# A change to a kernel

A Trainium2 kernel in raw Bass. Each change is traced through the code before it is run; then its result is given, and at the end why.

## The inputs

From the reference program:

~~~python
kernel_name = 'mk_xattn_ffn_d1_seqx_r4_9196b7'
~~~

The reference program's inputs, by name, type and shape:

~~~text
x: float32 [4, 512, 512]
ctx_1024: float32 [4, 512, 256]
L0_xattn_in_proj_w: float32 [512, 256]
L0_xattn_conv_w: float32 [512, 1, 4]
L0_xattn_conv_b: float32 [512]
L0_xattn_x_proj_w: float32 [48, 512]
L0_xattn_dt_proj_w: float32 [512, 16]
L0_xattn_dt_proj_b: float32 [512]
L0_xattn_A_log: float32 [512, 16]
L0_xattn_D: float32 [512]
L0_ffn_gate_w: float32 [16, 512]
L0_ffn_w_gate_up: float32 [16, 512, 704]
L0_ffn_w_down: float32 [16, 352, 512]
L0_ffn_shared_gate_up: float32 [512, 1408]
L0_ffn_shared_down: float32 [704, 512]
~~~

## The kernel

This version passes the check below. Parts that the changes do not touch are left out, as marked.

~~~python
import concourse.bass as bass
from concourse import mybir
from contextlib import ExitStack
F32 = mybir.dt.float32
I32 = mybir.dt.int32
U32 = mybir.dt.uint32
F32R = mybir.dt.float32r
ALU = mybir.AluOpType
ACT = mybir.ActivationFunctionType
AX = mybir.AxisListType
P = 128
B, L = 4, 512
DM, H = 256, 512
DT, NE = H // P, 16
NS, RK = 16, 16
NX = RK + 1 + 2 * NS
I = 352
IT = [(0, 128), (128, 128), (256, 96)]
KH = H // P
T = B * L
NT = T // P
TB = L // P
K = 2
UNITS = T * K // P + NE - 1
SPARE = 2 * P
EPS = 1e-5
GRP = 4
NG = NS // GRP
STEPS = DT * NS
RING_H, RING_G, RING_P = 3, 6, 2
POOL_N = (1, 5, 9, 13)
DVE_N = tuple(n for n in range(NS) if n not in POOL_N)
ORDER = (0, 2, 3, 1, 4, 6, 7, 5, 8, 10, 11, 9, 12, 14, 15, 13)
NV, NP = len(DVE_N), len(POOL_N)
SKIP_AT, DU_AT = 8, 2
EXPS_AT, SOFT_AT, LOGS_AT, GAP_AT, CLEAR_AT = (3, 4, 5, 6), (5, 6, 7, 8), 8, (10, 11, 12, 13), 10
RSTD_AFTER = 1
BEYOND = 2240
SWISH_AFTER = 1
SPLIT = 10
PE_AT = (1, 1, 2, 4, 4, 4, 4, 5, 5, 5, 6, 8, 8, 8, 8, 9, 10)
LATE_AT = (0, 0, 0, 0, 1, 2, 3, 4, 5, 6, 6, 6, 6, 6, 6, 6, 6)
XN_TURN_AT = (12, 9)
GATE_AT, HT_AT, XN_AT, XNT_AT = 9, 4, (14, 10), (15, 15)
TAKE_AT, LOGITS_AT, GATED_AT, HIDDEN_AT, STATS_AT, ADD_AT = 2, 5, 4, (12, 15), (8, 1), 15
def last_in_bank(k):
    if k >= RING_H:
        return k - RING_H
    return max(m for m in range(STEPS) if m % RING_H == k) - STEPS
def by_vector(n):
    return sum(m < n for m in DVE_N)
def by_pool(n):
    return sum(m < n for m in POOL_N)
def program(nc, x, ctxT, inT, convw, convb, xpT, dtT, dtb, alog, dskip, gateT, wgu, wdn, sgu, sdn, out):
    bc_d = nc.dram_tensor("bc_scratch", [B, 2 * NS, L], F32, kind="Internal").ap()
    u_d = nc.dram_tensor("u_scratch", [B, P, DT, L], F32, kind="Internal").ap()
    dt_d = nc.dram_tensor("dt_scratch", [B, P, DT, L], F32, kind="Internal").ap()
    sz_d = nc.dram_tensor("silu_z_scratch", [B, P, DT, L], F32, kind="Internal").ap()
    x1_d = nc.dram_tensor("x1_scratch", [T, H], F32, kind="Internal").ap()
    xn_d = nc.dram_tensor("xn_scratch", [T + SPARE, H], F32, kind="Internal").ap()
    def batch_rows(t, b):
        return t[bass.ds(b * L, L), :].rearrange("(t p) h -> p t h", p=P)
    with ExitStack() as stack:
        def sb(name, shape, dt=F32):
            return stack.enter_context(nc.sbuf_tensor(name, shape, dt))
        def sem(name):
            return stack.enter_context(nc.semaphore(name))
        bank = [stack.enter_context(nc.psum_tensor(f"bank{i}", [P, 512], F32)) for i in range(8)]
        XIN, XDB, DTP = bank[0:2], bank[2], bank[4:8]
        SZT = ((bank[3], bank[3], bank[2], bank[3]), (bank[3], bank[2], bank[3], bank[2]))
        HS, Y, GU, YO, TP = bank[0:3], bank[3], bank[4:6], bank[6], bank[7]
        G, U = GU
        LG = YO[:, 0:NE]
        RANK, TOT, TABLE = bank[0], bank[3], bank[7]
        TX, TH, ROUNDED = bank[3], bank[7], bank[0:3]
# ... lines 76 to 90 left out
        halves = sb("halves", [P, TB])
        pre = ExitStack()
        def psb(name, shape, dt=F32):
            return pre.enter_context(nc.sbuf_tensor(name, shape, dt))
        p_in = psb("p_in", [P, 2, H])
        p_ctx = [psb("p_ctx0", [P, 2, L])]
        p_acc = psb("p_acc", [P, DT, L])
        p_u = psb("p_u", [P, DT, L])
        p_sz = psb("p_sz", [P, TB, H])
        p_x = [psb("p_x0", [P, TB, H])]
# ... lines 101 to 103 left out
        p_e = psb("p_e", [P, DT, L])
# ... lines 105 to 108 left out
        p_mv = psb("p_mv", [P, TB, 2])
        p_ve = psb("p_ve", [P, TB])
        p_rs = psb("p_rs", [P, TB])
# ... lines 112 to 116 left out
        dbu = scan.enter_context(nc.sbuf_tensor("dbu", [P, NS, L], F32))
        gs = scan.enter_context(nc.sbuf_tensor("gs", [P, RING_G, L], F32))
# ... lines 119 to 133 left out
        f_nm = sb("f_nm", [P, TB])
# ... lines 135 to 141 left out
        def msb(name, shape, dt=F32):
            return slots.enter_context(nc.sbuf_tensor(name, shape, dt))
# ... lines 144 to 153 left out
        e_gu1 = raw.enter_context(nc.sbuf_tensor("e_gu1", [P, KH, 2 * I], F32))
# ... lines 155 to 192 left out
        bcs = both.enter_context(nc.sbuf_tensor("bcs", [P, 2, NS, L], F32))
# ... lines 194 to 208 left out
        names = """in_loaded conv_loaded const_loaded weights_loaded ctx_loaded z0_loaded z1_loaded consts_made tables_made
# ... lines 210 to 217 left out
            trash_stored rt_max rt_exp rt_mask rt_rank rt_oh rt_table tables_ready
            gu0_loaded gu1_loaded gate_split gu_split dn_loaded dn_split rounded_done lo_done xT_split e_taken hT_split gidx_ready w_copied
            gx0_loaded gx1_loaded ex_ready exT_copied eg_ready eu_ready esg_ready eh_ready ehT_ready ehT_copied
            ey_ready ey_taken scattered tstat_done route_step idx_step waits_passed""".split()
        s = {n: sem(n) for n in names}
        (in_loaded, conv_loaded, const_loaded, weights_loaded, ctx_loaded, z0_loaded, z1_loaded, consts_made, tables_made,
         xin_ready, acc_ready, conv_done, u_ready, u_stored, xd_ready, xd_copied, bc_stored,
# ... lines 225 to 246 left out
        at = names.index("ex_ready")
        (ex_ready, exT_copied, eg_ready, eu_ready, esg_ready, eh_ready, ehT_ready, ehT_copied,
         ey_ready, ey_taken, scattered, tstat_done, route_step, idx_step, waits_passed) = [s[n] for n in names[at:at + 15]]
        block = stack.enter_context(nc.Block())
        def held(eng):
            eng.sem_inc(waits_passed)
        def from_one(eng, count):
            eng.sem_inc(count, 1)
        def wait(eng, sem_, count):
            if count > 0:
                eng.wait_ge(sem_, count)
        @block.sync
        def _(sp):
            for count in (out_stored, xn0_stored, xn1_stored):
                from_one(sp, count)
            def load_ctx(b):
                wait(sp, xin_ready, (b - 1) * DT)
                sp.dma_start(p_ctx[b % 2][:], ctxT[b:b + 1].rearrange("a (t p) l -> p (a t) l", p=P)).then_inc(ctx_loaded, 16)
            def load_x(b):
                wait(sp, z_turned, (b - 1) * TB)
                sp.dma_start(p_x[b % 2][:], batch_rows(x, b)).then_inc(z_loaded[b % 2], 16)
            def dt_store(b):
                sp.wait_ge(dt_ready, b * DT + DT)
                sp.dma_start(dt_d[b:b + 1].rearrange("a p t l -> p (a t) l"), p_dt[:]).then_inc(dt_stored, 16)
            def sz_store(b):
                sp.wait_ge(sz_ready, b * TB + TB)
                sp.dma_start(sz_d[b:b + 1].rearrange("a p t l -> p (a t) l"), p_sz[:]).then_inc(sz_stored, 16)
            def u_store(b):
                sp.wait_ge(u_ready, b * DT + DT)
                sp.dma_start(u_d[b:b + 1].rearrange("a p t l -> p (a t) l"), p_u[:]).then_inc(u_stored, 16)
            def bc_store(b):
                sp.wait_ge(xd_copied, b + 1)
                sp.dma_start(bc_d[b:b + 1].rearrange("a n l -> (a n) l"), p_xd[RK + 1:NX, :]).then_inc(bc_stored, 16)
            def load_bc(b, g, which):
                dst, row, done = ((Bs, 0, b_loaded), (Cs, NS, c_loaded))[which]
                src = bc_d[bass.ds(b, 1), row + g * GRP:row + (g + 1) * GRP, :].rearrange("a n l -> a (n l)")
                sp.dma_start(dst[:, g * GRP:(g + 1) * GRP, :].rearrange("p n l -> p (n l)"),
                             src.to_broadcast([P, GRP * L])).then_inc(done[g], 16)
            def load_dtu(b, q):
                par = q % 2
                sp.dma_start(m_dt[:, par, :], dt_d[bass.ds(b, 1), :, q, :].rearrange("a p l -> p (a l)")).then_inc(d_loaded[par], 16)
                sp.dma_start(m_u[:, par, :], u_d[bass.ds(b, 1), :, q, :].rearrange("a p l -> p (a l)")).then_inc(u_loaded[par], 16)
            def load_xsz(b, q):
                par = q % 2
                sp.dma_start(m_x[:, par], batch_rows(x, b)[:, :, q * P:(q + 1) * P]).then_inc(x_loaded[par], 16)
                sp.dma_start(m_szT[:, par, :], sz_d[bass.ds(b, 1), :, q, :].rearrange("a p l -> p (a l)")).then_inc(s_loaded[par], 16)
            for dst, src in ((c_conv[:], convw), (c_convb[:], convb)):
                sp.dma_start(dst, src).then_inc(conv_loaded, 16)
            sp.dma_start(p_in[:], inT.rearrange("(t p) n -> p t n", p=P)).then_inc(in_loaded, 16)
            load_ctx(0)
            sp.dma_start(p_x[0][:], batch_rows(x, 0)).then_inc(z_loaded[0], 16)
            xp_rows = xpT.rearrange("(t p) n -> p t n", p=P)
            for dst, src in ((p_xp[:, :, 0:RK], xp_rows[:, :, 0:RK]), (p_xp[:, :, RK + 1:NX], xp_rows[:, :, RK:RK + 2 * NS]),
# ... lines 300 to 303 left out
            load_ctx(1)
            sp.dma_start(p_x[1][:], batch_rows(x, 1)).then_inc(z_loaded[1], 16)
            sp.wait_ge(ctx_loaded, 32)
            load_ctx(2)
# ... lines 308 to 320 left out
            load_bc(0, 1, 0)
            load_bc(0, 2, 0)
            u_store(2)
            dt_store(1)
            bc_store(2)
            sz_store(2)
            load_bc(0, 3, 0)
            load_bc(0, 0, 1)
            load_dtu(0, 0)
            load_dtu(0, 1)
            load_bc(0, 1, 1)
            dt_store(2)
            sz_store(3)
            u_store(3)
            sp.wait_ge(z_turned, B * TB)
            sp.wait_ge(sz_stored, 16)
            load_xsz(0, 0)
# ... lines 338 to 349 left out
            def xt_load(j, jb):
                sp.wait_ge(x1_stored, jb * 16 * DT + 16 * DT)
                sp.dma_start(xt[:, j[1], :], x1_d[bass.ds(j[0] * P, P), :]).then_inc(xt_loaded[j[1]], 16)
            def xn_store(j):
                sp.wait_ge(xn_ready, j[0] + 1)
                sp.dma_start(xn_d[bass.ds(j[0] * P + SPARE, P), :], f_xn[:, j[1] % 2, :]).then_inc(xn_stored[j[1] % 2], 16)
            def out_store(f):
                sp.wait_ge(down_added, 1 + f[0] + 1)
                sp.dma_start(out[bass.ds(f[0] * P, P), :], xt[:, (f[1] + 2) % 4, :]).then_inc(out_stored, 16)
            def slot(b, q, rows, last=False):
                i = b * DT + q
                later = not (isinstance(b, int) and b == 0 and q == 0)
                more = later and not (last and q == DT - 1)
                nb, nq = (b, q + 1) if q < DT - 1 else (b + 1, 0)
                new_bc = q == DT - 1 and not last
                j = ((b - 1) * DT + q, q)
                if more:
                    sp.wait_ge(exp_done, i * NS)
                    sp.wait_ge(w_ready, i)
                    sp.wait_ge(du_ready, i)
                    held(sp)
                    load_dtu(nb, nq)
                if new_bc:
                    for g in range(NG):
                        sp.wait_ge(dbu_ready, i * NG + g + 1)
                        load_bc(b + 1, g, 0)
                if later:
                    x1_store(*((b, q - 1) if q else (b - 1, DT - 1)), i - 1)
                if more:
                    sp.wait_ge(x1_stored, i * 16)
                    held(sp)
                    load_xsz(nb, nq)
                if rows:
                    sp.wait_ge(out_stored, 1 + j[0] * 16)
                    held(sp)
                    if q == 0:
                        xt_load(j, b - 1)
                    if q < TB - 1:
                        xt_load((j[0] + 1, q + 1), b - 1)
                if new_bc:
                    for g in range(NG):
                        sp.wait_ge(g_ready, i * NV + by_vector(g * GRP + GRP))
                        sp.wait_ge(gp_ready, i * NP + by_pool(g * GRP + GRP))
                        load_bc(b + 1, g, 1)
                        if rows and g == 2:
                            out_store(j)
                            xn_store(j)
                elif rows:
                    out_store(j)
                    xn_store(j)
# ... lines 400 to 414 left out
            def load_gu(e, ring):
                sp.dma_start(e_gu[ring][:], wgu[bass.ds(e, 1)].rearrange("a (t p) n -> p (a t) n", p=P)).then_inc(gu_loaded[ring], 16)
            def load_dn(e):
                sp.dma_start(e_dn[:, 0:2, :], wdn[bass.ds(e, 1), 0:2 * P, :].rearrange("a (t p) n -> p (a t) n", p=P)).then_inc(dn_loaded, 16)
                sp.dma_start(e_dn[0:IT[2][1], 2, :], wdn[bass.ds(e, 1), 2 * P:I, :].rearrange("a p n -> (a p) n")).then_inc(dn_loaded, 16)
            x1_store(B - 1, DT - 1, B * DT - 1)
            first = NT - TB
            sp.wait_ge(out_stored, 1 + first * 16)
            for q in range(2):
                xt_load((first + q, q), B - 1)
            sp.wait_ge(ymm_done, B * STEPS)
            load_gu(0, 0)
            load_dn(0)
            out_store((first, 0))
            sp.wait_ge(out_stored, 1 + (first + 1) * 16)
            xt_load((first + 2, 2), B - 1)
            xn_store((first, 0))
            out_store((first + 1, 1))
            sp.wait_ge(out_stored, 1 + (first + 2) * 16)
            xt_load((NT - 1, TB - 1), B - 1)
            for q in range(1, TB):
                xn_store((first + q, q))
            for f in range(first + 2, NT + 1):
                out_store((f, f % TB))
# ... lines 439 to 456 left out
        def _(pe):
            mm = nc.tensor.matmul
            for count in (xnT_ready, hT_ready, down_ready, eu_ready, ey_ready):
                from_one(pe, count)
            pe.wait_ge(in_loaded, 16)
            def x_in(b, q):
                if q == 0:
                    pe.wait_ge(ctx_loaded, b * 16 + 16)
                wait(pe, conv_done, b * DT + q - 1)
                for t in range(2):
                    last = mm(XIN[q % 2][:], p_in[:, t, q * P:(q + 1) * P], p_ctx[b % 2][:, t, :], start=t == 0, stop=t == 1)
                last.then_inc(xin_ready, 1)
            def z_turn(b, q):
                pe.wait_ge(z_norm, b * TB + q + 1)
                final = b == B - 1
                if q == 0:
                    wait(pe, sz_ready, b * TB)
                elif q == (1 if final else 2):
                    pe.wait_ge(xd_copied, b + (not final))
                else:
                    pe.wait_ge(sz_ready, b * TB + ((0, 1, 0, 2), (0, 0, 1, 2))[final][q])
                for t in range(TB):
                    last = nc.tensor.transpose(SZT[final][q][:, t * P:(t + 1) * P], p_x[b % 2][:, q, t * P:(t + 1) * P], ident[:])
                last.then_inc(z_turned, 1)
            def x_dbl(b):
                wait(pe, sz_ready, b * TB + TB * (b == B - 1))
                for q in range(DT):
                    pe.wait_ge(u_ready, b * DT + q + 1)
                    last = mm(XDB[0:NX, :], p_xp[:, q, :], p_u[:, q, :], start=q == 0, stop=q == DT - 1)
                last.then_inc(xd_ready, 1)
            def dt_in(b, q):
                pe.wait_ge(xd_copied, b + 1)
                wait(pe, dt_ready, (b - 1) * DT + q + 1)
                mm(DTP[q][:], p_dtw[:, q * P:(q + 1) * P], p_xd[0:RK + 1, :], start=True, stop=True).then_inc(dtp_ready, 1)
            for q in range(DT):
                x_in(0, q)
            x_in(1, 0)
            x_in(1, 1)
            pe.wait_ge(consts_made, 7)
            pe.wait_ge(const_loaded, 16 * 7)
            for b in range(B - 1):
                z_turn(b, 0)
                x_dbl(b)
                z_turn(b, 1)
                x_in(b + 1, 2)
                dt_in(b, 0)
                z_turn(b, 2)
                z_turn(b, 3)
                dt_in(b, 1)
                x_in(b + 1, 3)
                dt_in(b, 2)
                dt_in(b, 3)
                if b < B - 2:
                    x_in(b + 2, 0)
                    x_in(b + 2, 1)
            for q in range(TB):
                z_turn(B - 1, q)
            x_dbl(B - 1)
            for q in range(DT):
                dt_in(B - 1, q)
            def add_turned(tile, first, final):
                for t in range(TB):
                    last = mm(Y[:, t * P:(t + 1) * P], tile[:, t * P:(t + 1) * P], ident[:], is_transpose=True,
# ... lines 520 to 587 left out
            def slot(b, q, rows):
                i = b * DT + q
                late, early = [], []
                if rows:
                    f = ((b - 1) * DT + q, q)
                    late = shared(f, f[0] + 1, residual=True)[SPLIT:]
                    early = shared((f[0] + 1, (q + 1) % TB), f[0] + 1)[:SPLIT]
                elif q == DT - 1:
                    early = shared((0, 0), 0)[:SPLIT]
                if rows:
                    router(f, f[0], f[0])
                for piece in early[0:PE_AT[0]] + late[0:LATE_AT[0]]:
                    piece()
                for n in range(NS):
                    y_sum(b, q, n)
                    for piece in early[PE_AT[n]:PE_AT[n + 1]] + late[LATE_AT[n]:LATE_AT[n + 1]]:
                        piece()
                    if rows and n == XN_TURN_AT[q > 0]:
                        xn_turn(f, i)
# ... lines 607 to 615 left out
            def whole(f, routed):
                for piece in shared(f, routed):
                    piece()
# ... lines 619 to 647 left out
            def expert_of(k):
                e = pe.value_load(t_expi[0:1, bass.ds(k, 1)], min_val=0, max_val=NE - 1)
                return e, e % 2
# ... lines 651 to 714 left out
        def _(act):
# ... lines 716 to 719 left out
            def conv_first(b, q):
                act.wait_ge(xin_ready, b * DT + q + 1)
                f(p_acc[:, q, :], XIN[q % 2][:], ACT.Identity, scale=c_conv[:, q, 3:4], bias=c_convb[:, q:q + 1]).then_inc(acc_ready, 1)
            def conv_again(b, q):
                act.wait_ge(u_ready, (b - 1) * DT + q + 1)
                conv_first(b, q)
            def silu_u(b):
                wait(act, u_stored, b * 16)
                for q in range(DT):
                    act.wait_ge(conv_done, b * DT + q + 1)
                    f(p_u[:, q, :], p_acc[:, q, :], ACT.Silu).then_inc(u_ready, 1)
            def silu_z(b, q):
                if q == 0:
                    wait(act, sz_stored, b * 16)
                act.wait_ge(z_turned, b * TB + q + 1)
                f(p_sz[:, q, :], SZT[b == B - 1][q][:], ACT.Silu).then_inc(sz_ready, 1)
            def xd_copy(b):
                act.wait_ge(xd_ready, b + 1)
                wait(act, bc_stored, b * 16)
                f(p_xd[:], XDB[0:NX, :], ACT.Identity, bias=ident[0:NX, RK:RK + 1]).then_inc(xd_copied, 1)
            def exps(b, q):
                act.wait_ge(dtp_ready, b * DT + q + 1)
                wait(act, gap_ready, (b - 1) * DT + q + 1)
                f(p_e[:, q, :], DTP[q][:], ACT.Abs).then_inc(abs_done, 1)
                act.wait_ge(abs_done, b * DT + q + 1)
                f(p_e[:, q, :], p_e[:, q, :], ACT.Exp, scale=-1.0).then_inc(e_ready, 1)
            def logs(b):
                for q in range(DT):
                    act.wait_ge(wm_ready, b * DT + q + 1)
                    f(p_e[:, q, :], DTP[q][:], ACT.Ln, bias=1.0).then_inc(ln_ready, 1)
            for q in range(DT):
                conv_first(0, q)
            for b in range(B - 1):
                silu_u(b)
                conv_again(b + 1, 0)
                conv_again(b + 1, 1)
                silu_z(b, 0)
                xd_copy(b)
                silu_z(b, 1)
                conv_again(b + 1, 2)
                silu_z(b, 2)
                silu_z(b, 3)
                if b == 0:
                    act.wait_ge(const_loaded, 16 * 7)
                    f(c_a[:], c_alog[:], ACT.Exp).then_inc(a_exp, 1)
                exps(b, 0)
                conv_again(b + 1, 3)
                for q in range(1, DT):
                    exps(b, q)
                logs(b)
            for q in range(TB):
                silu_z(B - 1, q)
            silu_u(B - 1)
            act.wait_ge(a_ready, 1)
            def decay(b, q, n):
                k = q * NS + n
                if not (isinstance(b, int) and b == 0 and k < RING_H):
                    m = last_in_bank(k)
                    if m % NS in POOL_N:
                        act.wait_ge(scan_done, b * STEPS + m + 1)
                    else:
                        act.wait_ge(g_ready, (b * DT + m // NS) * NV + by_vector(m % NS) + 1)
                if isinstance(b, int) and b == 0 and k == 2:
                    act.wait_ge(xd_copied, B)
                if n == 0:
                    act.wait_ge(d_loaded[q % 2], b * 32 + (q // 2) * 16 + 16)
                f(HS[k % RING_H][:], m_dt[:, q % 2, :], ACT.Exp, scale=c_a[:, q, n:n + 1]).then_inc(exp_done, 1)
# ... lines 787 to 792 left out
            def gate(fx, c):
                act.wait_ge(gate_ready, 2 * fx[0] + c + 1)
                act.wait_ge(h_ready, 1 + 2 * fx[0])
                f(f_sg[:, c, :], GU[c][:, 0:I], ACT.Tanh, scale=0.5)
                f(f_g[:, c, :], GU[c][:, 0:I], ACT.Copy, scale=0.5).then_inc(sg_ready, 1)
                act.wait_ge(sg_ready, 2 * fx[0] + c + 1)
                f(f_sg[:, c, :], f_sg[:, c, :], ACT.Identity, bias=1.0).then_inc(raised, 1)
            def hT_copy(fx, c):
                act.wait_ge(hT_ready, 1 + 2 * fx[0] + c + 1)
                act.wait_ge(down_ready, 1 + fx[0])
                f(f_hT[:, c, 0:2, :], GU[c][:, 0:2 * P].rearrange("p (t j) -> p t j", t=2), ACT.Copy)
                f(f_hT[0:96, c, 2, :], GU[c][0:96, 2 * P:3 * P], ACT.Copy).then_inc(hT_copied, 1)
            def xn(j, stored):
                act.wait_ge(norm_ready, j[0] + 1)
                act.wait_ge(xn_stored[j[1] % 2], 1 + stored)
                act.wait_ge(xnT_ready, 1 + j[0] - (isinstance(j[0], int) and j[0] > 0))
                f(f_xn[:, j[1] % 2, :], xt[:, j[1], :], ACT.Identity, scale=f_rs[:, j[1]:j[1] + 1], bias=f_nm[:, j[1]:j[1] + 1]).then_inc(xn_ready, 1)
# ... lines 810 to 813 left out
            def lg_copy(fx):
                act.wait_ge(lg_ready, fx[0] + 1)
                f(logits[:, bass.ds(fx[0], 1), :].rearrange("p a e -> p (a e)"), LG, ACT.Copy).then_inc(lg_copied, 1)
            def row_out(fx):
                act.wait_ge(down_ready, 1 + fx[0] + 1)
                f(xt[:, (fx[1] + 2) % 4, :], YO[:], ACT.Copy).then_inc(down_added, 1)
            def slot(b, q, rows):
                j = ((b - 1) * DT + q, q)
                first = isinstance(b, int) and b == 0 and q == 0
                for n in range(NS):
                    decay(b, q, n)
                    if first and n == 1:
                        xd_copy(B - 1)
                    if first and n in EXPS_AT:
                        exps(B - 1, EXPS_AT.index(n))
                    if first and n == LOGS_AT:
                        logs(B - 1)
                    if rows and n == ADD_AT:
                        row_out(j)
                    if rows and n == LOGITS_AT:
                        lg_copy(j)
                    if n == DU_AT:
                        skip(b, q)
                    if rows and n == HT_AT:
                        hT_copy(j, 0)
                        hT_copy(j, 1)
                    if n == GATE_AT:
                        for c in range(2):
                            if rows:
                                gate((j[0] + 1, (q + 1) % TB), c)
                            elif q == DT - 1:
                                gate((0, 0), c)
                    if rows and n == XN_AT[q > 0]:
                        xn(j, ((b - 1) * 2 + q // 2) * 16)
                    if rows and n == XNT_AT[q > 0]:
                        xnT_copy(j, j[0])
# ... lines 850 to 863 left out
            def xn_of(q):
                xn((first + q, q), ((first + q) // 2) * 16)
            def xnT_of(q):
                xnT_copy((first + q, q), first + q - 1)
# ... lines 868 to 939 left out
        def _(pool):
# ... lines 941 to 950 left out
            g.affine_select(out=upper[:], in_=upper[:], compare_op=ALU.is_gt, fill=0.0, base=0,
                            pattern=[[1, P]], channel_multiplier=-1).then_inc(consts_made, 1)
            g.iota(iota_row[:], [[1, P]], base=0, channel_multiplier=0, allow_small_or_imprecise_dtypes=True).then_inc(consts_made, 1)
            g.iota(part[:], [[0, 1]], base=0, channel_multiplier=1, allow_small_or_imprecise_dtypes=True).then_inc(tables_made, 1)
            pool.wait_ge(consts_made, 7)
            def normalise(b):
                pool.wait_ge(z_var, b + 1)
                g.tensor_tensor(p_rs[:], p_ve[:], halves[:], ALU.pow).then_inc(z_rstd, 1)
                pool.wait_ge(z_rstd, b + 1)
                for q in range(TB):
                    row = p_x[b % 2][:, q, :]
                    g.tensor_scalar(row, row, p_mv[:, q, 0:1], p_rs[:, q:q + 1], ALU.subtract, ALU.mult).then_inc(z_norm, 1)
            for b in range(B):
                normalise(b)
            def slot(b, q, rows):
                i = b * DT + q
                pool.wait_ge(u_loaded[q % 2], b * 32 + (q // 2) * 16 + 16)
                pool.wait_ge(d_loaded[q % 2], b * 32 + (q // 2) * 16 + 16)
                if not (isinstance(i, int) and i == 0):
                    pool.wait_ge(dbu_ready, i * NG)
                g.tensor_tensor(m_w[:, 0, :], m_u[:, q % 2, :], m_dt[:, q % 2, :], ALU.mult).then_inc(w_ready, 1)
                pool.wait_ge(w_ready, i + 1)
                for gr in range(NG):
                    if isinstance(i, int) and i == 0:
                        for done, count in (((xin_ready, B * DT),), ((u_ready, B * DT),), ((u_stored, 16 * B), (xd_ready, B)), ((sz_stored, 16 * B),))[gr]:
                            pool.wait_ge(done, count)
                    else:
                        times_c(*((b, q - 1) if q else (b - 1, DT - 1)), POOL_N[gr])
                    pool.wait_ge(b_loaded[gr], b * 16 + 16)
                    if not (isinstance(b, int) and i == 0):
                        pool.wait_ge(scan_done, (i - 1) * NS + gr * GRP + GRP)
                    part_ = dbu[:, gr * GRP:(gr + 1) * GRP, :]
                    w = m_w[:, 0:1, :].to_broadcast([P, GRP, L])
                    g.tensor_tensor(part_, Bs[:, gr * GRP:(gr + 1) * GRP, :], w, ALU.mult).then_inc(dbu_ready, 1)
                    if rows and gr == SWISH_AFTER:
                        swish(((b - 1) * DT + q, q))
                    if rows and q == 1 and gr == RSTD_AFTER:
                        rstd(((b - 1) * DT, 0))
                if rows and q:
                    rstd(((b - 1) * DT + q, q))
# ... lines 991 to 1075 left out
        def _(dve):
# ... lines 1077 to 1080 left out
            def z_stats(b):
                dve.wait_ge(z_loaded[b % 2], b // 2 * 16 + 16)
                for t in range(TB):
                    last = v.bn_stats(p_st[:, t, :], p_x[b % 2][:, t, :])
                last.then_inc(zstat_done, 1)
                dve.wait_ge(zstat_done, b * 2 + 1)
                wait(dve, z_norm, b * TB)
                for t in range(TB):
                    last = v.bn_aggr(p_mv[:, t, :], p_st[:, t, :])
                last.then_inc(zstat_done, 1)
                dve.wait_ge(zstat_done, b * 2 + 2)
                v.tensor_scalar(p_ve[:], p_mv[:, :, 0:2][:, :, 1], EPS, None, ALU.add).then_inc(z_var, 1)
            def taps(b, q):
                dve.wait_ge(acc_ready, b * DT + q + 1)
                for back in range(1, 4):
                    if back > 1:
                        dve.wait_ge(tap_done, (b * DT + q) * 2 + back - 1)
                    a = p_acc[:, q, back:L]
                    ins = v.scalar_tensor_tensor(a, XIN[q % 2][:, 0:L - back], c_conv[:, q, 3 - back:4 - back], a, ALU.mult, ALU.add)
                    ins.then_inc(tap_done if back < 3 else conv_done, 1)
            def soft(b, q):
                dve.wait_ge(e_ready, b * DT + q + 1)
                wait(dve, dt_stored, b * 16)
                v.scalar_tensor_tensor(p_dt[:, q, :], DTP[q][:], 0.0, p_e[:, q, :], ALU.max, ALU.add).then_inc(sum_ready, 1)
                dve.wait_ge(sum_ready, b * DT + q + 1)
                v.tensor_scalar(DTP[q][:], p_e[:, q, :], 1.0, 1.0, ALU.add, ALU.subtract).then_inc(wm_ready, 1)
            def gap(b, q):
                dve.wait_ge(ln_ready, b * DT + q + 1)
                v.tensor_tensor(DTP[q][:], p_e[:, q, :], DTP[q][:], ALU.subtract).then_inc(gap_ready, 1)
            def total(b, q):
                dve.wait_ge(gap_ready, b * DT + q + 1)
                v.scalar_tensor_tensor(p_dt[:, q, :], DTP[q][:], 0.0, p_dt[:, q, :], ALU.min, ALU.add).then_inc(dt_ready, 1)
            taps(0, 0)
            taps(0, 1)
            z_stats(0)
            taps(0, 2)
            taps(0, 3)
            z_stats(1)
            for b in range(B - 1):
                for q in range(3):
                    taps(b + 1, q)
                soft(b, 0)
                taps(b + 1, 3)
                for q in range(1, DT):
                    soft(b, q)
                if b == 0:
                    dve.wait_ge(a_exp, 1)
                    v.tensor_scalar(c_a[:], c_a[:], -1.0, None, ALU.mult).then_inc(a_ready, 1)
                if b + 2 < B:
                    z_stats(b + 2)
                for q in range(DT):
                    gap(b, q)
                for q in range(DT):
                    total(b, q)
            def scan(b, q, n):
                k = q * NS + n
                if n % GRP == 0:
                    dve.wait_ge(dbu_ready, (b * DT + q) * NG + n // GRP + 1)
                dve.wait_ge(exp_done, b * STEPS + k + 1)
                h = HS[k % RING_H][:]
                to = h
                if n in POOL_N:
                    i, at = b * DT + q, by_pool(n)
                    if not (isinstance(i, int) and i == 0 and at < RING_P):
                        dve.wait_ge(gp_ready, i * NP + at - RING_P + 1)
                    to = h_p[:, at % RING_P, :]
                v.tensor_tensor_scan(to, h, dbu[:, n, :], 0.0, ALU.mult, ALU.add).then_inc(scan_done, 1)
# ... lines 1148 to 1192 left out
            def slot(b, q, rows):
                i = b * DT + q
                later = not (isinstance(b, int) and b == 0 and q == 0)
                j = ((b - 1) * DT + q, q)
                for n in range(NS):
                    scan(b, q, n)
                    if isinstance(b, int) and b == 0:
                        if q == 0 and n in SOFT_AT:
                            soft(B - 1, SOFT_AT.index(n))
                        if q == 0 and n in GAP_AT:
                            gap(B - 1, GAP_AT.index(n))
                        if q == 0 and n - 1 in GAP_AT:
                            total(B - 1, GAP_AT.index(n - 1))
                        if q == 2 and n == CLEAR_AT:
                            clear()
                    if n and n - 1 in DVE_N:
                        times_c(b, q, n - 1)
                    if n == TAKE_AT and later:
                        take_y(*((b, i - 1, q - 1) if q else (b - 1, i - 1, DT - 1)), i - DT if rows else 0)
                    if n == GATED_AT and later:
                        gated(*((b, i - 1, q - 1) if q else (b - 1, i - 1, DT - 1)))
                    for c in range(2):
                        if n == HIDDEN_AT[c]:
                            if rows:
                                hidden((j[0] + 1, (q + 1) % TB), c)
                            elif q == DT - 1:
                                hidden((0, 0), c)
                    if rows:
                        if n == STATS_AT[q > 0]:
                            stats(j, b - 1)
                times_c(b, q, NS - 1)
# ... lines 1224 to 1235 left out
            PIECES = 2 * KH + 3
            def split(e, ring, end, stages=(0, 1, 2)):
                gate, up = [[(P, t, half * I, I) for t in range(KH)] for half in range(2)]
                dn = [(n, t, 0, H) for t, (r, n) in enumerate(IT)]
                for stage, at, raw, hi, lo, loaded, used, done, pieces in (
                        (0, 0, e_gu[ring], e_gu_hi, e_gu_lo, gu_loaded[ring], eu_ready, gate_split, gate),
                        (1, KH, e_gu[ring], e_gu_hi, e_gu_lo, gu_loaded[ring], eu_ready, gu_split, up),
                        (2, 2 * KH, e_dn, e_dn_hi, e_dn_lo, None, ey_ready, dn_split, dn)):
                    if stage not in stages:
                        continue
                    def rounded(j):
                        n, t, c, w = pieces[j]
                        if at + j > 2:
                            dve.wait_ge(lo_done, e * PIECES + at + j - 2)
                        v.tensor_copy(ROUNDED[(at + j) % 3][0:n, 0:w].bitcast(F32R), raw[0:n, t, c:c + w]).then_inc(rounded_done, 1)
                    def parts(j):
                        n, t, c, w = pieces[j]
                        hi_part = ROUNDED[(at + j) % 3]
                        dve.wait_ge(rounded_done, e * PIECES + at + j + 1)
                        v.tensor_copy(hi[0:n, ring, t, c:c + w], hi_part[0:n, 0:w].bitcast(F32R))
                        v.tensor_tensor(lo[0:n, ring, t, c:c + w], raw[0:n, t, c:c + w], hi_part[0:n, 0:w], ALU.subtract).then_inc(lo_done, 1)
                    if loaded is None:
                        dve.wait_ge(dn_loaded, (e + 1) * 32)
                    else:
                        dve.wait_ge(loaded, (e - ring) * 8 + 16)
                    rounded(0)
                    if end is not None:
                        dve.wait_ge(used, 1 + end)
                    for j in range(len(pieces)):
                        if j + 1 < len(pieces):
                            rounded(j + 1)
                        parts(j)
                    dve.wait_ge(lo_done, e * PIECES + at + len(pieces))
                    dve.sem_inc(done, 1)
# ... lines 1270 to 1370 left out
_INS = ["x", "ctxT", "inT", "convw", "convb", "xpT", "dtT", "dtb", "alog", "dskip", "gateT", "wgu", "wdn", "sgu", "sdn"]
def kernel(x, ctx_1024, L0_xattn_in_proj_w, L0_xattn_conv_w, L0_xattn_conv_b, L0_xattn_x_proj_w, L0_xattn_dt_proj_w,
# ... lines 1373 to 1377 left out
    def by_channel(a):
        a = np.asarray(a)
        return a.reshape(DT, P, -1).transpose(1, 0, 2)
# ... lines 1381 to 1391 left out
    for name in _INS:
        arrays[f"in_{name}"] = np.ascontiguousarray(data[name])
        args.append(nc.dram_tensor(f"in_{name}", list(data[name].shape), F32, kind="ExternalInput").ap())
    out = nc.dram_tensor("out_rows", [T + SPARE, H], F32, kind="ExternalOutput").ap()
# ... lines 1396 to 1399 left out
~~~

## The check

Each version is built for the chip and then run in the instruction-level simulator with its race detector on. The run must end, and the outputs must be finite and agree with the reference within bounds. A version can fail by a data race, a semaphore race, a deadlock, NaN or inf, wrong values, a read of memory that it has not written, or a refusal by the build. The simulator fills memory that was never written with NaN and refuses most reads of bytes that still belong to an earlier tile.

## Change 1, to the kernel above

~~~diff
--- before.py
+++ after.py
@@ -33,16 +33,17 @@
 ORDER = (0, 2, 3, 1, 4, 6, 7, 5, 8, 10, 11, 9, 12, 14, 15, 13)
 NV, NP = len(DVE_N), len(POOL_N)
 SKIP_AT, DU_AT = 8, 2
-EXPS_AT, SOFT_AT, LOGS_AT, GAP_AT, CLEAR_AT = (3, 4, 5, 6), (5, 6, 7, 8), 8, (10, 11, 12, 13), 10
+EXPS_AT, SOFT_AT, LOGS_AT, GAP_AT, CLEAR_AT = (3, 4, 5, 6), 7, 8, (11, 12, 13, 14), 10
 RSTD_AFTER = 1
 BEYOND = 2240
-SWISH_AFTER = 1
+SWISH_AFTER = 0
+BY_SCALAR = (1, 2)
 SPLIT = 10
-PE_AT = (1, 1, 2, 4, 4, 4, 4, 5, 5, 5, 6, 8, 8, 8, 8, 9, 10)
-LATE_AT = (0, 0, 0, 0, 1, 2, 3, 4, 5, 6, 6, 6, 6, 6, 6, 6, 6)
+PE_AT = (3, 3, 4, 4, 5, 5, 6, 6, 7, 7, 8, 8, 9, 9, 9, 10, 10)
+LATE_AT = (0, 0, 0, 1, 1, 2, 2, 3, 3, 5, 5, 6, 6, 6, 6, 6, 6)
 XN_TURN_AT = (12, 9)
-GATE_AT, HT_AT, XN_AT, XNT_AT = 9, 4, (14, 10), (15, 15)
-TAKE_AT, LOGITS_AT, GATED_AT, HIDDEN_AT, STATS_AT, ADD_AT = 2, 5, 4, (12, 15), (8, 1), 15
+GATE_AT, HT_AT, XN_AT, XNT_AT = (6, 8), 2, (14, 10), (15, 15)
+TAKE_AT, LOGITS_AT, GATED_AT, HIDDEN_AT, STATS_AT, ADD_AT = 2, 5, 4, (9, 13), (8, 1), 15
 def last_in_bank(k):
     if k >= RING_H:
         return k - RING_H
@@ -67,7 +68,7 @@
             return stack.enter_context(nc.semaphore(name))
         bank = [stack.enter_context(nc.psum_tensor(f"bank{i}", [P, 512], F32)) for i in range(8)]
         XIN, XDB, DTP = bank[0:2], bank[2], bank[4:8]
-        SZT = ((bank[3], bank[3], bank[2], bank[3]), (bank[3], bank[2], bank[3], bank[2]))
+        SZT = ((bank[3], bank[3], bank[2], bank[3]), (bank[3], bank[0], bank[1], bank[3]))
         HS, Y, GU, YO, TP = bank[0:3], bank[3], bank[4:6], bank[6], bank[7]
         G, U = GU
         LG = YO[:, 0:NE]
@@ -218,7 +219,7 @@
             trash_stored rt_max rt_exp rt_mask rt_rank rt_oh rt_table tables_ready
             gu0_loaded gu1_loaded gate_split gu_split dn_loaded dn_split rounded_done lo_done xT_split e_taken hT_split gidx_ready w_copied
             gx0_loaded gx1_loaded ex_ready exT_copied eg_ready eu_ready esg_ready eh_ready ehT_ready ehT_copied
-            ey_ready ey_taken scattered tstat_done route_step idx_step waits_passed""".split()
+            ey_ready ey_taken scattered tstat_done route_step idx_step waits_passed row_scaled norm_made""".split()
         s = {n: sem(n) for n in names}
         (in_loaded, conv_loaded, const_loaded, weights_loaded, ctx_loaded, z0_loaded, z1_loaded, consts_made, tables_made,
          xin_ready, acc_ready, conv_done, u_ready, u_stored, xd_ready, xd_copied, bc_stored,
@@ -247,6 +248,7 @@
         at = names.index("ex_ready")
         (ex_ready, exT_copied, eg_ready, eu_ready, esg_ready, eh_ready, ehT_ready, ehT_copied,
          ey_ready, ey_taken, scattered, tstat_done, route_step, idx_step, waits_passed) = [s[n] for n in names[at:at + 15]]
+        row_scaled, norm_made = s["row_scaled"], s["norm_made"]
         block = stack.enter_context(nc.Block())
         def held(eng):
             eng.sem_inc(waits_passed)
@@ -290,10 +292,12 @@
                 par = q % 2
                 sp.dma_start(m_x[:, par], batch_rows(x, b)[:, :, q * P:(q + 1) * P]).then_inc(x_loaded[par], 16)
                 sp.dma_start(m_szT[:, par, :], sz_d[bass.ds(b, 1), :, q, :].rearrange("a p l -> p (a l)")).then_inc(s_loaded[par], 16)
+            in_rows = inT.rearrange("(t p) n -> p t n", p=P)
+            load_ctx(0)
+            sp.dma_start(p_in[:, :, 0:2 * P], in_rows[:, :, 0:2 * P]).then_inc(in_loaded, 16)
+            sp.dma_start(p_in[:, :, 2 * P:H], in_rows[:, :, 2 * P:H]).then_inc(in_loaded, 16)
             for dst, src in ((c_conv[:], convw), (c_convb[:], convb)):
                 sp.dma_start(dst, src).then_inc(conv_loaded, 16)
-            sp.dma_start(p_in[:], inT.rearrange("(t p) n -> p t n", p=P)).then_inc(in_loaded, 16)
-            load_ctx(0)
             sp.dma_start(p_x[0][:], batch_rows(x, 0)).then_inc(z_loaded[0], 16)
             xp_rows = xpT.rearrange("(t p) n -> p t n", p=P)
             for dst, src in ((p_xp[:, :, 0:RK], xp_rows[:, :, 0:RK]), (p_xp[:, :, RK + 1:NX], xp_rows[:, :, RK:RK + 2 * NS]),
@@ -321,13 +325,13 @@
             load_bc(0, 1, 0)
             load_bc(0, 2, 0)
             u_store(2)
+            load_dtu(0, 0)
             dt_store(1)
             bc_store(2)
+            load_dtu(0, 1)
             sz_store(2)
+            load_bc(0, 0, 1)
             load_bc(0, 3, 0)
-            load_bc(0, 0, 1)
-            load_dtu(0, 0)
-            load_dtu(0, 1)
             load_bc(0, 1, 1)
             dt_store(2)
             sz_store(3)
@@ -422,16 +426,16 @@
             sp.wait_ge(out_stored, 1 + first * 16)
             for q in range(2):
                 xt_load((first + q, q), B - 1)
-            sp.wait_ge(ymm_done, B * STEPS)
-            load_gu(0, 0)
-            load_dn(0)
             out_store((first, 0))
             sp.wait_ge(out_stored, 1 + (first + 1) * 16)
             xt_load((first + 2, 2), B - 1)
+            sp.wait_ge(ymm_done, B * STEPS)
+            load_gu(0, 0)
             xn_store((first, 0))
             out_store((first + 1, 1))
             sp.wait_ge(out_stored, 1 + (first + 2) * 16)
             xt_load((NT - 1, TB - 1), B - 1)
+            load_dn(0)
             for q in range(1, TB):
                 xn_store((first + q, q))
             for f in range(first + 2, NT + 1):
@@ -462,25 +466,34 @@
             def x_in(b, q):
                 if q == 0:
                     pe.wait_ge(ctx_loaded, b * 16 + 16)
+                if b == 0 and q == 2:
+                    pe.wait_ge(in_loaded, 32)
                 wait(pe, conv_done, b * DT + q - 1)
                 for t in range(2):
                     last = mm(XIN[q % 2][:], p_in[:, t, q * P:(q + 1) * P], p_ctx[b % 2][:, t, :], start=t == 0, stop=t == 1)
                 last.then_inc(xin_ready, 1)
             def z_turn(b, q):
-                pe.wait_ge(z_norm, b * TB + q + 1)
+                if b == 0 and q in BY_SCALAR:
+                    pe.wait_ge(row_scaled, BY_SCALAR.index(q) + 1)
+                else:
+                    pe.wait_ge(z_norm, b * TB + (q + 1 if b else 2 + q // 3 * 2))
                 final = b == B - 1
                 if q == 0:
                     wait(pe, sz_ready, b * TB)
-                elif q == (1 if final else 2):
-                    pe.wait_ge(xd_copied, b + (not final))
+                elif final and q < 3:
+                    pe.wait_ge(conv_done, b * DT + q + 2)
+                elif q == 2:
+                    pe.wait_ge(xd_copied, b + 1)
                 else:
-                    pe.wait_ge(sz_ready, b * TB + ((0, 1, 0, 2), (0, 0, 1, 2))[final][q])
+                    pe.wait_ge(sz_ready, b * TB + (1 if final else (0, 1, 0, 2)[q]))
                 for t in range(TB):
                     last = nc.tensor.transpose(SZT[final][q][:, t * P:(t + 1) * P], p_x[b % 2][:, q, t * P:(t + 1) * P], ident[:])
                 last.then_inc(z_turned, 1)
-            def x_dbl(b):
-                wait(pe, sz_ready, b * TB + TB * (b == B - 1))
+            def x_dbl(b, between=lambda: None):
+                wait(pe, sz_ready, b * TB)
                 for q in range(DT):
+                    if q == DT - 1:
+                        between()
                     pe.wait_ge(u_ready, b * DT + q + 1)
                     last = mm(XDB[0:NX, :], p_xp[:, q, :], p_u[:, q, :], start=q == 0, stop=q == DT - 1)
                 last.then_inc(xd_ready, 1)
@@ -491,24 +504,30 @@
             for q in range(DT):
                 x_in(0, q)
             x_in(1, 0)
-            x_in(1, 1)
             pe.wait_ge(consts_made, 7)
             pe.wait_ge(const_loaded, 16 * 7)
             for b in range(B - 1):
-                z_turn(b, 0)
-                x_dbl(b)
-                z_turn(b, 1)
+                if b:
+                    z_turn(b, 0)
+                x_dbl(b, between=lambda: z_turn(b, 1) if b else None)
+                if b:
+                    z_turn(b, 3)
+                x_in(b + 1, 1)
+                if b == 0:
+                    z_turn(b, 0)
+                dt_in(b, 0)
+                if b == 0:
+                    z_turn(b, 1)
+                z_turn(b, 2)
+                dt_in(b, 1)
+                dt_in(b, 2)
+                if b == 0:
+                    z_turn(b, 3)
+                dt_in(b, 3)
                 x_in(b + 1, 2)
-                dt_in(b, 0)
-                z_turn(b, 2)
-                z_turn(b, 3)
-                dt_in(b, 1)
                 x_in(b + 1, 3)
-                dt_in(b, 2)
-                dt_in(b, 3)
                 if b < B - 2:
                     x_in(b + 2, 0)
-                    x_in(b + 2, 1)
             for q in range(TB):
                 z_turn(B - 1, q)
             x_dbl(B - 1)
@@ -723,15 +742,15 @@
             def conv_again(b, q):
                 act.wait_ge(u_ready, (b - 1) * DT + q + 1)
                 conv_first(b, q)
-            def silu_u(b):
-                wait(act, u_stored, b * 16)
-                for q in range(DT):
-                    act.wait_ge(conv_done, b * DT + q + 1)
-                    f(p_u[:, q, :], p_acc[:, q, :], ACT.Silu).then_inc(u_ready, 1)
+            def silu_u(b, q):
+                if q == 0:
+                    wait(act, u_stored, b * 16)
+                act.wait_ge(conv_done, b * DT + q + 1)
+                f(p_u[:, q, :], p_acc[:, q, :], ACT.Silu).then_inc(u_ready, 1)
             def silu_z(b, q):
                 if q == 0:
                     wait(act, sz_stored, b * 16)
-                act.wait_ge(z_turned, b * TB + q + 1)
+                act.wait_ge(z_turned, b * TB + ((1, 2, 4, 3)[q] if 0 < b < B - 1 else q + 1))
                 f(p_sz[:, q, :], SZT[b == B - 1][q][:], ACT.Silu).then_inc(sz_ready, 1)
             def xd_copy(b):
                 act.wait_ge(xd_ready, b + 1)
@@ -743,34 +762,53 @@
                 f(p_e[:, q, :], DTP[q][:], ACT.Abs).then_inc(abs_done, 1)
                 act.wait_ge(abs_done, b * DT + q + 1)
                 f(p_e[:, q, :], p_e[:, q, :], ACT.Exp, scale=-1.0).then_inc(e_ready, 1)
-            def logs(b):
-                for q in range(DT):
-                    act.wait_ge(wm_ready, b * DT + q + 1)
-                    f(p_e[:, q, :], DTP[q][:], ACT.Ln, bias=1.0).then_inc(ln_ready, 1)
+            def scale_row(q):
+                act.wait_ge(norm_made, 1)
+                row = p_x[0][:, q, :]
+                f(row, row, ACT.Identity, scale=p_rs[:, q:q + 1], bias=f_nm[:, q:q + 1]).then_inc(row_scaled, 1)
+            def log(b, q):
+                act.wait_ge(wm_ready, b * DT + q + 1)
+                f(p_e[:, q, :], DTP[q][:], ACT.Ln, bias=1.0).then_inc(ln_ready, 1)
+            act.wait_ge(consts_made, 2)
+            f(p_rs[:], halves[:], ACT.Silu)
             for q in range(DT):
                 conv_first(0, q)
             for b in range(B - 1):
-                silu_u(b)
+                silu_u(b, 0)
                 conv_again(b + 1, 0)
-                conv_again(b + 1, 1)
-                silu_z(b, 0)
+                for q in range(1, DT):
+                    silu_u(b, q)
+                if b:
+                    silu_z(b, 0)
+                    silu_z(b, 1)
+                else:
+                    for q in BY_SCALAR:
+                        scale_row(q)
                 xd_copy(b)
-                silu_z(b, 1)
-                conv_again(b + 1, 2)
-                silu_z(b, 2)
-                silu_z(b, 3)
-                if b == 0:
+                if b:
+                    silu_z(b, 3)
+                    conv_again(b + 1, 1)
+                    silu_z(b, 2)
+                else:
+                    conv_again(b + 1, 1)
+                    for q in range(TB):
+                        silu_z(b, q)
                     act.wait_ge(const_loaded, 16 * 7)
                     f(c_a[:], c_alog[:], ACT.Exp).then_inc(a_exp, 1)
-                exps(b, 0)
+                for q in range(DT):
+                    exps(b, q)
+                conv_again(b + 1, 2)
+                log(b, 0)
+                log(b, 1)
                 conv_again(b + 1, 3)
-                for q in range(1, DT):
-                    exps(b, q)
-                logs(b)
+                log(b, 2)
+                log(b, 3)
+            for q in range(DT):
+                silu_u(B - 1, q)
             for q in range(TB):
                 silu_z(B - 1, q)
-            silu_u(B - 1)
             act.wait_ge(a_ready, 1)
+            act.wait_ge(sz_ready, B * TB - 1)
             def decay(b, q, n):
                 k = q * NS + n
                 if not (isinstance(b, int) and b == 0 and k < RING_H):
@@ -827,7 +865,8 @@
                     if first and n in EXPS_AT:
                         exps(B - 1, EXPS_AT.index(n))
                     if first and n == LOGS_AT:
-                        logs(B - 1)
+                        for k in range(DT):
+                            log(B - 1, k)
                     if rows and n == ADD_AT:
                         row_out(j)
                     if rows and n == LOGITS_AT:
@@ -837,12 +876,12 @@
                     if rows and n == HT_AT:
                         hT_copy(j, 0)
                         hT_copy(j, 1)
-                    if n == GATE_AT:
-                        for c in range(2):
-                            if rows:
-                                gate((j[0] + 1, (q + 1) % TB), c)
-                            elif q == DT - 1:
-                                gate((0, 0), c)
+                    if n in GATE_AT:
+                        c = GATE_AT.index(n)
+                        if rows:
+                            gate((j[0] + 1, (q + 1) % TB), c)
+                        elif q == DT - 1:
+                            gate((0, 0), c)
                     if rows and n == XN_AT[q > 0]:
                         xn(j, ((b - 1) * 2 + q // 2) * 16)
                     if rows and n == XNT_AT[q > 0]:
@@ -957,9 +996,15 @@
                 pool.wait_ge(z_var, b + 1)
                 g.tensor_tensor(p_rs[:], p_ve[:], halves[:], ALU.pow).then_inc(z_rstd, 1)
                 pool.wait_ge(z_rstd, b + 1)
+                if b == 0:
+                    g.tensor_tensor(f_nm[:], f_nm[:], p_rs[:], ALU.mult).then_inc(norm_made, 1)
                 for q in range(TB):
+                    if b == 0 and q in BY_SCALAR:
+                        continue
                     row = p_x[b % 2][:, q, :]
-                    g.tensor_scalar(row, row, p_mv[:, q, 0:1], p_rs[:, q:q + 1], ALU.subtract, ALU.mult).then_inc(z_norm, 1)
+                    g.tensor_scalar(row, row, p_mv[:, q, 0:1], p_rs[:, q:q + 1], ALU.subtract, ALU.mult).then_inc(z_norm, 1 if b else 2)
+                if b == 0:
+                    pool.wait_ge(row_scaled, len(BY_SCALAR))
             for b in range(B):
                 normalise(b)
             def slot(b, q, rows):
@@ -1089,6 +1134,8 @@
                     last = v.bn_aggr(p_mv[:, t, :], p_st[:, t, :])
                 last.then_inc(zstat_done, 1)
                 dve.wait_ge(zstat_done, b * 2 + 2)
+                if b == 0:
+                    v.tensor_scalar(f_nm[:], p_mv[:, :, 0:2][:, :, 0], -1.0, None, ALU.mult)
                 v.tensor_scalar(p_ve[:], p_mv[:, :, 0:2][:, :, 1], EPS, None, ALU.add).then_inc(z_var, 1)
             def taps(b, q):
                 dve.wait_ge(acc_ready, b * DT + q + 1)
@@ -1110,28 +1157,32 @@
             def total(b, q):
                 dve.wait_ge(gap_ready, b * DT + q + 1)
                 v.scalar_tensor_tensor(p_dt[:, q, :], DTP[q][:], 0.0, p_dt[:, q, :], ALU.min, ALU.add).then_inc(dt_ready, 1)
-            taps(0, 0)
-            taps(0, 1)
+            for q in range(DT):
+                taps(0, q)
             z_stats(0)
-            taps(0, 2)
-            taps(0, 3)
-            z_stats(1)
+            taps(1, 0)
             for b in range(B - 1):
-                for q in range(3):
-                    taps(b + 1, q)
-                soft(b, 0)
-                taps(b + 1, 3)
-                for q in range(1, DT):
+                if b:
+                    z_stats(b + 1)
+                    taps(b + 1, 0)
+                    for q in range(DT):
+                        total(b - 1, q)
+                taps(b + 1, 1)
+                if b == 0:
+                    z_stats(1)
+                taps(b + 1, 2)
+                for q in range(DT):
                     soft(b, q)
                 if b == 0:
                     dve.wait_ge(a_exp, 1)
                     v.tensor_scalar(c_a[:], c_a[:], -1.0, None, ALU.mult).then_inc(a_ready, 1)
-                if b + 2 < B:
-                    z_stats(b + 2)
-                for q in range(DT):
-                    gap(b, q)
-                for q in range(DT):
-                    total(b, q)
+                gap(b, 0)
+                gap(b, 1)
+                taps(b + 1, 3)
+                gap(b, 2)
+                gap(b, 3)
+            for q in range(DT):
+                total(B - 2, q)
             def scan(b, q, n):
                 k = q * NS + n
                 if n % GRP == 0:
@@ -1197,8 +1248,9 @@
                 for n in range(NS):
                     scan(b, q, n)
                     if isinstance(b, int) and b == 0:
-                        if q == 0 and n in SOFT_AT:
-                            soft(B - 1, SOFT_AT.index(n))
+                        if q == 0 and n == SOFT_AT:
+                            for k in range(DT):
+                                soft(B - 1, k)
                         if q == 0 and n in GAP_AT:
                             gap(B - 1, GAP_AT.index(n))
                         if q == 0 and n - 1 in GAP_AT:
~~~

### Trace

1. Hunks, in order.
- Constants: `SOFT_AT` becomes 7, `GAP_AT` shifts by one, and `SWISH_AFTER`, `PE_AT`, `LATE_AT`, `GATE_AT`, `HT_AT`, `HIDDEN_AT` move. `BY_SCALAR = (1, 2)` is new.
- `SZT` final row uses banks 3, 0, 1, 3.
- New semaphores `row_scaled` and `norm_made`.
- SP: `p_in` is loaded by two DMAs, both on `in_loaded`. `load_ctx(0)` moves first; `load_dtu`, `load_bc(0, 0, 1)`, `load_gu` and `load_dn` move.
- PE: `x_in` gains a wait at 32; `z_turn`, `x_dbl` and the batch loop are reordered.
- ACT: `silu_u` per q, `scale_row`, `log` per q, a dummy Silu into `p_rs`, `gate` split over two n.
- Pool: `f_nm` product, rows 1 and 2 skipped for b=0, `z_norm` by 2.
- DVE: `f_nm` negation; `taps`, `gap`, `total` reordered; `soft` grouped.

2. `SZT` final, banks 0 and 1. Can the transposes for b=3 overwrite a live XIN? q=1 waits `conv_done` 12+1+2 = 15, which is `taps(3, 2)`, the last reader of bank 0. q=2 waits 16, which is `taps(3, 3)` on bank 1. ACT's own read of each bank comes before `acc_ready`, on which those taps wait. q=3 in bank 3 waits `sz_ready` 13, after `silu_z(3, 0)`. `x_dbl(3)` uses bank 2, whose last reader was `silu_z(2, 2)`, covered by `sz_ready` 12. Later `decay` writes banks 0 and 1 after `act.wait_ge(sz_ready, B * TB - 1)`, 15, which covers q=0..2. The bank changes are ordered.

3. `in_loaded`. The lines are:
`sp.dma_start(p_in[:, :, 0:2 * P], ...).then_inc(in_loaded, 16)` and
`sp.dma_start(p_in[:, :, 2 * P:H], ...).then_inc(in_loaded, 16)`.
SP has no wait between them. PE opens with the unchanged `pe.wait_ge(in_loaded, 16)` and then multiplies by `p_in[:, t, 0:128]`. Which increments can bring the count to 16? Both DMAs are in flight together, so the total is 32 and the first 16 may come from either one or from a mixture. The Trainium skill's DMA page says that completion is not FIFO per issuing engine, and that with two DMAs in flight on one semaphore a wait for the first can pass on the second's early completions.

4. Does something else protect that first wait? `x_in(0, 0)` also waits `ctx_loaded` 16, counted by another DMA, which says nothing about `p_in`. The 32 wait stands only at `b == 0 and q == 2`. So the matmuls for q=0 and q=1 are guarded by 16 alone. In the old code one DMA of 16 was the only increment and 16 was its full count. Now the wait can be met by different increments, and the read of `p_in[:, :, 0:256]` is not ordered after its own load. This is at the very first PE instruction.

5. Is a similar pair present in printed lines that keep shared DMA semaphores safe? `sp.wait_ge(ctx_loaded, 32)` stands before `load_ctx(2)`; `dn_loaded` is shared by two DMAs but is waited on only at `(e + 1) * 32`; `xn_stored` is split by parity. Whether a wait stands between `load_ctx(0)` and `load_ctx(1)` lies in lines 300 to 303, left out. That does not alter step 3, whose two DMAs are adjacent in print.

6. Row scaling for b=0. Pool increments `z_norm` by 2 for q=0 and by 2 for q=3. PE waits 2 and 2+2 = 4; DVE's `z_stats(1)` waits 4. Rows 1 and 2 go to ACT after `norm_made` 1, and PE waits `row_scaled` 1 and 2. Who writes `f_nm` first? DVE writes `-mean` just before the `z_var` increment on its in-order queue, and Pool multiplies after `z_var` 1. The next overwrite of `p_rs` follows `pool.wait_ge(row_scaled, 2)`. The dummy Silu into `p_rs` precedes `conv_first` on ACT, and `z_var` follows `taps(0, *)`, which wait on `acc_ready`. The counts agree. Whether `halves` is written by `consts_made` 2 is in left-out lines.

7. Order cycle for b=0? PE: `x_dbl(0)`, `x_in(1, 1)`, `z_turn(0, 0)`, `dt_in(0, 0)`, `z_turn(0, 1)` on `sz_ready` 1, `z_turn(0, 2)`, two `dt_in`, `z_turn(0, 3)` on `sz_ready` 2, `dt_in(0, 3)`, then `x_in(1, 2)` on `conv_done` 5. ACT: `silu_u`, `scale_row`, `xd_copy`, `conv_again(1, 1)`, `silu_z` 0..3, `exps`, `conv_again(1, 2)`. DVE reaches `taps(1, 2)` with `acc_ready` 7 and then `soft`; ACT's `log(0, 0)` follows `conv_again(1, 2)`. Each wait points backward, so no cycle appears.

8. Middle batch b=1. PE turns rows 0, 1, 3, 2; ACT waits `z_turned` 4 + (1, 2, 4, 3). Row 3 is the third turn and row 2 the fourth, which matches. `z_turn(1, 3)` waits `sz_ready` 6, met by `silu_z(1, 1)`. `dt_in(1, 0)` waits `dt_ready` 1, from `total(0, 0)`, now behind `z_stats(2)` and `taps(2, 0)`. The latter needs `xin_ready` 9, from `x_in(2, 0)`, issued at the end of PE's b=0. `z_stats(2)` needs `load_x(2)`, whose SP position against `dt_store(0)` is in lines 308 to 320, left out, so that order cannot be settled.

9. `load_dtu(0, 0)` now precedes `dt_store(1)`. Is `dt_d[0]` already stored? `u_store(2)` waits `u_ready` 12; `silu_u(2, 3)` comes behind `log(1, 3)` on ACT, which waits `wm_ready` 8; that is `soft(1, 3)`, behind `wait(dve, dt_stored, 16)`. `u_d[0]` is covered by `u_stored` 32 ahead of `silu_u(2, 0)`. The load is ordered through this chain.

10. Scan slot 0. `soft` for all four k comes after scan 7, needing `decay` 7 and `exps` at n=3..6. ACT's logs at n=8 follow `decay` 8, whose bank needs only scan 5. DVE's `gap` starts at n=11, behind the logs. No cycle there. The new `PE_AT` and `GATE_AT` positions depend on `shared` and `hidden`, which are left out.

11. Weighing. The bank reuse, row scaling and printed batch order hold. The fault in steps 3 and 4 stands in printed lines and is met first: the wait for 16 on `in_loaded` has two unordered DMAs able to satisfy it. The forecast is a semaphore race on `in_loaded`; the associated `p_in` read would be its data-side symptom. The remaining doubt is how strictly the detector treats adjacent DMAs of one queue.

Verdict before the run: it fails with a semaphore race (chance of passing: 24 in 100).

### Result

The version failed with a semaphore race.

~~~text
SemaphoreRace: PE (I-700) waits for semaphore $100 in_loaded >= 16, which can be met by SP (I-56) (incremented it to 16) and also by SP (I-57) (incremented it to 32): on hardware the wait may pass after either.
~~~

## Trying a fix

Steps 3 and 4 found this fault. PE (I-700) is `pe.wait_ge(in_loaded, 16)`; SP (I-56) and SP (I-57) are likely the two `p_in` loads. The repair must make the count belong to the first half alone. A second semaphore does that and preserves the early start, which waiting for 32 at once would lose.

~~~diff
--- before.py
+++ after.py
@@ -220,5 +220,5 @@
             gu0_loaded gu1_loaded gate_split gu_split dn_loaded dn_split rounded_done lo_done xT_split e_taken hT_split gidx_ready w_copied
             gx0_loaded gx1_loaded ex_ready exT_copied eg_ready eu_ready esg_ready eh_ready ehT_ready ehT_copied
-            ey_ready ey_taken scattered tstat_done route_step idx_step waits_passed row_scaled norm_made""".split()
+            ey_ready ey_taken scattered tstat_done route_step idx_step waits_passed row_scaled norm_made in_rest_loaded""".split()
         s = {n: sem(n) for n in names}
         (in_loaded, conv_loaded, const_loaded, weights_loaded, ctx_loaded, z0_loaded, z1_loaded, consts_made, tables_made,
@@ -249,5 +249,5 @@
         (ex_ready, exT_copied, eg_ready, eu_ready, esg_ready, eh_ready, ehT_ready, ehT_copied,
          ey_ready, ey_taken, scattered, tstat_done, route_step, idx_step, waits_passed) = [s[n] for n in names[at:at + 15]]
-        row_scaled, norm_made = s["row_scaled"], s["norm_made"]
+        row_scaled, norm_made, in_rest_loaded = s["row_scaled"], s["norm_made"], s["in_rest_loaded"]
         block = stack.enter_context(nc.Block())
         def held(eng):
@@ -296,5 +296,5 @@
             load_ctx(0)
             sp.dma_start(p_in[:, :, 0:2 * P], in_rows[:, :, 0:2 * P]).then_inc(in_loaded, 16)
-            sp.dma_start(p_in[:, :, 2 * P:H], in_rows[:, :, 2 * P:H]).then_inc(in_loaded, 16)
+            sp.dma_start(p_in[:, :, 2 * P:H], in_rows[:, :, 2 * P:H]).then_inc(in_rest_loaded, 16)
             for dst, src in ((c_conv[:], convw), (c_convb[:], convb)):
                 sp.dma_start(dst, src).then_inc(conv_loaded, 16)
@@ -468,5 +468,5 @@
                     pe.wait_ge(ctx_loaded, b * 16 + 16)
                 if b == 0 and q == 2:
-                    pe.wait_ge(in_loaded, 32)
+                    pe.wait_ge(in_rest_loaded, 16)
                 wait(pe, conv_done, b * DT + q - 1)
                 for t in range(2):
~~~

Each semaphore now has one DMA and one full count of 16. The first wait covers the columns for q=0 and q=1; `in_rest_loaded` covers q=2 and, in PE order, all later reads. One more semaphore is needed, and the total in use is not fully printed. The larger risk is a second fault behind this one, in the moved `load_dtu` calls, the early wait on `consts_made` or the moved pieces of `shared`, all of which touch left-out lines. Chance of passing: 64 in 100.

The patched version passed the check.

The patched version passed: the run confirms that separate counts on `in_loaded` and `in_rest_loaded` remove the race, and no second fault showed; it was not run on a chip. The patch cures the fault. It gives up nothing of the change except one more semaphore: both loads stay adjacent, and the q=0 and q=1 matmuls still need only the first half.

## Why change 1 failed

The rule that decides the case comes from the Trainium skill's DMA page: each engine of a DMA adds its own +1 when its share lands, completions are not FIFO, and a threshold below the joint total of two DMAs in flight does not prove that either has landed. Sixteen increments can mix both loads while part of the first two blocks is missing. A chip is therefore exposed too: matmuls could read stale weights (not run).

In the kernel before the change the same wait was safe because one DMA, adding 16, was the only printed increment.

The trace in hindsight. The forecast was right. Step 3 decided it, and step 4 showed that q=0 and q=1 have only the 16 wait for `p_in`. False: step 3, "PE opens with the unchanged", and step 4, "the very first PE instruction": five `from_one` increments on PE stand before that wait. The finding does not depend on this.

Step 8 leaves open more than it had to: in the kernel before the change DVE already ran `z_stats(2)` ahead of `total(0, 0)`, and that kernel passed, so `load_x(2)` does not wait behind `dt_store(0)` on SP.

The result settles the doubt about the detector: the increments of these two adjacent DMAs of one queue on `in_loaded` are not taken as ordered. Steps 5, 6, 8 and 10 left points open on unprinted lines; the patched version, which leaves those places unchanged, passed.

To carry over. When one DMA load is split into two that count on the same semaphore, recheck every older wait: a threshold below the joint total no longer proves that either part has landed, unless the second load is ordered after that wait or after the first load's full count.
